# A change to a kernel

A Trainium2 kernel in raw Bass. Each change is traced through the code before it is run; then its result is given, and at the end why.

## The inputs

From the reference program:

~~~python
kernel_name = 'mk_perceiver_d4_seqx_r4_8d9d63'
~~~

The reference program's inputs, by name, type and shape:

~~~text
x: float32 [16, 64, 256]
ctx_1024: float32 [16, 1601, 256]
mask_Bx1x1xS2_fk0: float32 [16, 1, 1, 1601]
mask_BxS2_ik0: int32 [16, 1601]
L0_xattn_Wq: float32 [256, 256]
L0_xattn_bq: float32 [256]
L0_xattn_Wk: float32 [256, 256]
L0_xattn_bk: float32 [256]
L0_xattn_Wv: float32 [256, 256]
L0_xattn_bv: float32 [256]
L0_xattn_Wo: float32 [256, 256]
L0_xattn_bo: float32 [256]
L0_attn_qkv_w: float32 [768, 256]
L0_attn_proj_w: float32 [256, 256]
L0_attn_proj_b: float32 [256]
L0_attn_slopes: float32 [16]
L0_ffn_gate_w: float32 [64, 256]
L0_ffn_gate_bias: float32 [64]
L0_ffn_Wg: float32 [64, 176, 256]
L0_ffn_Wu: float32 [64, 176, 256]
L0_ffn_Wd: float32 [64, 256, 176]
L0_ffn_Sg: float32 [352, 256]
L0_ffn_Su: float32 [352, 256]
L0_ffn_Sd: float32 [256, 352]
L1_xattn_Wq: float32 [256, 256]
L1_xattn_bq: float32 [256]
L1_xattn_Wk: float32 [256, 256]
L1_xattn_bk: float32 [256]
L1_xattn_Wv: float32 [256, 256]
L1_xattn_bv: float32 [256]
L1_xattn_Wo: float32 [256, 256]
L1_xattn_bo: float32 [256]
L1_attn_Wq: float32 [256, 1024]
L1_attn_Wk: float32 [256, 1024]
L1_attn_Wv: float32 [256, 1024]
L1_attn_Wo: float32 [1024, 256]
L1_ffn_fast_b: float32 [16, 16]
L1_ffn_w_fc: float32 [1024, 256]
L1_ffn_w_proj: float32 [256, 1024]
L1_ffn_u: float32 [1024, 16]
L1_ffn_v: float32 [16, 256]
L1_ffn_gate: float32 []
L2_xattn_Wq: float32 [256, 256]
L2_xattn_bq: float32 [256]
L2_xattn_Wk: float32 [256, 256]
L2_xattn_bk: float32 [256]
L2_xattn_Wv: float32 [256, 256]
L2_xattn_bv: float32 [256]
L2_xattn_Wh: float32 [256, 256]
L2_xattn_bh: float32 [256]
L2_attn_lower_bound: float32 [256]
L2_attn_W_in: float32 [256, 768]
L2_attn_b_in: float32 [768]
L2_attn_W_out: float32 [256, 256]
L2_attn_b_out: float32 [256]
L2_attn_gamma: float32 [256]
L2_attn_beta: float32 [256]
L2_ffn_router_w: float32 [256, 14]
L2_ffn_w1: float32 [14, 256, 512]
L2_ffn_b1: float32 [14, 512]
L2_ffn_w2: float32 [14, 512, 256]
L2_ffn_b2: float32 [14, 256]
L3_xattn_Wq: float32 [256, 256]
L3_xattn_bq: float32 [256]
L3_xattn_Wk: float32 [256, 256]
L3_xattn_bk: float32 [256]
L3_xattn_Wv: float32 [256, 256]
L3_xattn_bv: float32 [256]
L3_xattn_Wo: float32 [256, 256]
L3_xattn_bo: float32 [256]
L3_attn_Wq: float32 [256, 256]
L3_attn_bq: float32 [256]
L3_attn_Wk: float32 [256, 256]
L3_attn_bk: float32 [256]
L3_attn_Wv: float32 [256, 256]
L3_attn_bv: float32 [256]
L3_ffn_W1: float32 [1024, 256]
L3_ffn_b1: float32 [1024]
L3_ffn_W2: float32 [256, 1024]
L3_ffn_b2: float32 [256]
L3_ffn_scale: float32 []
~~~

## The kernel

This version passes the check below. Parts that the changes do not touch are left out, as marked.

~~~python
from contextlib import ExitStack, contextmanager
import numpy as np
import concourse.bass as bass
from concourse import mybir
F32 = mybir.dt.float32
I32 = mybir.dt.int32
ALU = mybir.AluOpType
ACT = mybir.ActivationFunctionType
AX = mybir.AxisListType
P = 128
B, S, D = 16, 64, 256
TOK = B * S
TILES = TOK // P
KC = D // P
HALF = 512
CTX = 1601
HEADS = 16
PAIRS = HEADS // 2
# ... lines 19 to 23 left out
def stage(nc, names):
    sems = [nc.alloc_semaphore(f"{n}_{nc.next_id()}") for n in names.split()]
    with ExitStack() as mem:
        block = mem.enter_context(nc.Block())
        yield (block, *sems)
    nc.clear_and_free_semaphores(sems)
    nc.all_engine_barrier()
def spread(ap, shape):
    return ap.to_broadcast(list(shape))
class Net:
    def __init__(self, nc, dram, ctx):
        self.nc, self.dram = nc, dram
        self.ctx = ctx
        self.x = self.sb("x_tok", [P, TILES, D])
        self.xnT = self.sb("xnT", [P, KC, TOK])
        self.actT = self.sb("actT", [P, 8, TOK])
        self.ident = self.sb("ident", [P, P])
        self.stack2 = self.sb("stack2", [P, S])
        self.ones = self.sb("ones", [P, P])
        self.parity = self.sb("parity", [P, 14])
        self.eps = self.sb("eps", [P, 1])
        self.ps = [ctx.enter_context(nc.psum_tensor(f"bank{i}", [P, 1024], F32)) for i in range(4)]
    def sb(self, name, shape, dt=F32, ctx=None):
        return (ctx or self.ctx).enter_context(self.nc.sbuf_tensor(name, shape, dt))
    def bank(self, i):
        return self.ps[i // 2][:, (i % 2) * 512:(i % 2) * 512 + 512]
# ... lines 50 to 53 left out
        def _(sp):
            sp.dma_start(net.x[:], d["x"].rearrange("(t p) n -> p t n", p=P)).then_inc(loaded, 16)
            sp.dma_start(net.ident[:], d["ident"]).then_inc(loaded, 16)
            sp.dma_start(net.stack2[:], d["stack2"]).then_inc(loaded, 16)
            sp.dma_start(net.parity[:], d["parity"]).then_inc(loaded, 16)
            sp.wait_ge(loaded, 64)
        @block.vector
        def _(dve):
            nc.vector.memset(net.eps[:], EPS).then_inc(eps_set, 1)
            nc.vector.memset(net.ones[:], 1.0).then_inc(eps_set, 1)
            dve.wait_ge(eps_set, 2)
def norm(net, tag, src, gamma=None, beta=None):
    nc, d = net.nc, net.dram
    with ExitStack() as mem, stage(nc, "chain stats_ready std_ready xn_ready turned taken cols") as (
# ... lines 68 to 76 left out
            def _(sp):
                sp.dma_start(gb[:, 0:KC], d[gamma]).then_inc(cols, 16)
                sp.dma_start(gb[:, KC:2 * KC], d[beta]).then_inc(cols, 16)
# ... lines 80 to 107 left out
        def _(pe):
            for t in range(TILES):
                pe.wait_ge(xn_ready, t + 1)
                for c in range(KC):
                    last = nc.tensor.transpose(net.bank(t % 8)[:, c * P:(c + 1) * P],
                                               xn[:, t, c * P:(c + 1) * P], net.ident[:])
                last.then_inc(turned, 1)
def project(net, tag, w, bias, chunks=KC, extra=None, src=None, w_sb=None, out=None):
    nc, d = net.nc, net.dram
    src = src or net.actT
    with ExitStack() as mem, stage(nc, "w_in made added stored") as (block, w_in, made, added, stored):
        wsb = w_sb or net.sb(tag + "_w", [P, chunks, D], ctx=mem)
        brow = net.sb(tag + "_b", [1, D], ctx=mem)
        @block.sync
        def _(sp):
            if not w_sb:
                sp.dma_start(wsb[:], d[w].rearrange("(c p) n -> p c n", p=P)).then_inc(w_in, 16)
            if bias:
                sp.dma_start(brow[:], d[bias]).then_inc(w_in, 16)
            if out is not None:
                for t in range(TILES):
                    sp.wait_ge(added, t + 1)
                    sp.dma_start(out[t * P:(t + 1) * P, :], net.x[:, t, :]).then_inc(stored, 16)
                sp.wait_ge(stored, 16 * TILES)
        @block.tensor
        def _(pe):
            if bias or not w_sb:
                pe.wait_ge(w_in, 16 * (bool(bias) + (not w_sb)))
            for t in range(TILES):
                dst = net.bank(t % 8)[:, 0:D]
                if bias:
                    nc.tensor.matmul(dst, net.ones[0:1, :], brow[:], start=True, stop=False)
                for k, (a, b) in enumerate(extra(t) if extra else []):
                    nc.tensor.matmul(dst, a, b, start=(k == 0 and not bias), stop=False)
                for c in range(chunks):
                    last = nc.tensor.matmul(dst, src[:, c, t * P:(t + 1) * P], wsb[:, c, :],
                                            start=(c == 0 and not bias and not extra), stop=(c == chunks - 1))
                last.then_inc(made, 1)
        @block.vector
        def _(dve):
            for t in range(TILES):
                dve.wait_ge(made, t + 1)
                nc.vector.tensor_tensor(net.x[:, t, :], net.x[:, t, :], net.bank(t % 8)[:, 0:D],
                                        ALU.add).then_inc(added, 1)
def cross_attention(net, tag, wq, bq, wk, bk, wv, bv, mask=None):
    nc, d = net.nc, net.dram
    USES = 8 + 2 * PAIRS
    V_USE = 8
    SPLIT = 1024
    PART = [(0, SPLIT), (SPLIT, CTX)]
# ... lines 158 to 167 stand in the diff
        turn_free = (turn_free0, turn_free1)
        wts = net.sb(tag + "_w", [P, 3, KC, D], ctx=mem)
        cols = net.sb(tag + "_cols", [P, 2, KC], ctx=mem)
        bvb = net.sb(tag + "_bv", [P, D], ctx=mem)
        ctxT = net.sb(tag + "_ctx", [P, 2, KC, CTX], ctx=mem)
        kT = net.sb(tag + "_kT", [P, KC, CTX], ctx=mem)
        v = net.sb(tag + "_v", [P, 2, KEY_TILES, D], ctx=mem)
        prob = net.sb(tag + "_p", [P, RING, CTX], ctx=mem)
        probT = net.sb(tag + "_pT", [P, 2, KEY_TILES, P], ctx=mem)
        qb = net.sb(tag + "_q", [P, 2, KC, 8, S], ctx=mem)
        mbias = net.sb(tag + "_m", [P, 2, CTX], ctx=mem) if mask else None
        scrap = net.sb(tag + "_scrap", [P, 2], ctx=mem)
        part_max = net.sb(tag + "_mx", [P, RING, 2], ctx=mem)
# ... lines 181 to 187 stand in the diff
        outs = (net.bank(6), net.bank(7))
        def q_psum(u):
            return outs[u][:, 384:512].rearrange("p (c s) -> p c s", c=KC)
        def o_psum(u):
            return outs[u][:, 0:2 * P].rearrange("p (c e s) -> p c e s", c=KC, e=2)
        def score_use(hp):
            return (4 if hp < 2 else 8) + 2 * hp
        def batches(eng, one):
            with eng.Fori(0, B // 2 - 1) as i:
                one(i, 0, False)
                one(i, 1, False)
            one(B // 2 - 1, 0, False)
            one(B // 2 - 1, 1, True)
# ... lines 201 to 203 left out
        def _(sp):
            for n, w in enumerate((wq, wk, wv)):
                sp.dma_start(wts[:, n], d[w].rearrange("(c p) n -> p c n", p=P)).then_inc(w_in, 16)
            sp.dma_start(cols[:, 0], d[bq]).then_inc(bias_in, 16)
            sp.dma_start(cols[:, 1], d[bk]).then_inc(bias_in, 16)
            sp.dma_start(bvb[:], spread(d[bv], (P, D))).then_inc(bias_in, 16)
            def load_context(b, u):
                sp.dma_start(ctxT[:, u], d["ctxT"][bass.ds(b, 1)].rearrange("o c p n -> p (o c) n")).then_inc(ctx_in[u], 16)
            def load_mask(b, u):
                sp.dma_start((mbias[:, u].bitcast(I32) if mask == "mask_int" else mbias[:, u]),
                             spread(d[mask][bass.ds(b, 1)], (P, CTX))).then_inc(mask_in[u], 16)
# ... lines 215 to 218 left out
            with sp.Fori(0, B // 2 - 1) as i:
                for u in range(2):
# ... lines 221 to 223 left out
                    if mask:
                        sp.wait_ge(negmax_ready, b * PAIRS + PAIRS)
                        load_mask(b + 2, u)
        @block.tensor
        def _(pe):
# ... lines 229 to 232 left out
            def project_q(i, u):
                b = 2 * i + u
                pe.wait_ge(o_taken, 2 * b + 2)
# ... lines 236 to 239 left out
                last.then_inc(q_full, 1)
# ... lines 241 to 252 left out
            def project_v(i, u):
                b = 2 * i + u
                for g, (lo, hi) in enumerate(GROUPS):
                    slot = start_use(b, V_USE + g)
                    for t in range(lo, hi):
                        n = P if t < KEY_TILES - 1 else LAST_KEYS
                        for k in range(KC):
                            last = nc.tensor.matmul(slot[0:n, (t - lo) * D:(t - lo + 1) * D],
                                                    ctxT[:, u, k, t * P:t * P + n], wts[:, 2, k, :],
                                                    start=(k == 0), stop=(k == KC - 1))
                    last.then_inc(slot_full, 1)
            def scores(i, u, hp):
                b, c, j = 2 * i + u, hp // 4, hp % 4
                if hp == 0:
                    pe.wait_ge(q_ready, b * 16 + 16)
                if hp in (0, 4):
                    pe.wait_ge(kept, b * 4 + 2 * (hp // 4) + 2)
                for h, (lo, hi) in enumerate(PART):
                    slot = start_use(b, score_use(hp) + h)
                    for a in range(lo, hi, HALF):
                        z = min(a + HALF, hi)
                        last = nc.tensor.matmul(slot[:, a - lo:z - lo], qb[:, u, c, 2 * j:2 * j + 2, :], kT[:, c, a:z],
                                                start=True, stop=True)
# ... lines 276 to 290 stand in the diff
                for f in turn_free:
                    pe.wait_ge(f, b * 2 * PAIRS + 2 * hp + 3)
                if hp == 0:
                    for f in slot_free:
                        pe.wait_ge(f, b * (USES // 2) + V_USE // 2 + 3)
                for t in range(KEY_TILES):
                    n = P if t < KEY_TILES - 1 else LAST_KEYS
                    last = nc.tensor.matmul(outs[u][32 * j:32 * j + 32, c * P:(c + 1) * P],
                                            v[0:n, u, t, hp * 32:(hp + 1) * 32], probT[0:n, hp % 2, t, :],
                                            start=(t == 0), stop=(t == KEY_TILES - 1))
                last.then_inc(pv_done, 1)
            def one(i, u, last):
                nxt = following(i, u)
                for n in range(PAIRS):
# ... lines 305 to 326 left out
        def _(dve):
            dve.sem_inc(slot_free0, 1)
            dve.sem_inc(slot_free1, 1)
            dve.sem_inc(turn_free0, 1)
            dve.sem_inc(turn_free1, 1)
            dve.sem_inc(turn_full, 4 * RING)
            dve.sem_inc(pv_done, 2)
            dve.sem_inc(o_taken, 4)
# ... lines 335 to 359 left out
            def take_scores(i, u, hp):
# ... lines 361 to 364 left out
                for h, (lo, hi) in enumerate(PART):
                    use = score_use(hp) + h
                    dve.wait_ge(slot_full, b * USES + use + 1)
                    src, dst = slots[use % 2][:, 0:hi - lo], prob[:, s, lo:hi]
# ... lines 369 to 380 left out
            def take_turn(i, u, hp):
                b = 2 * i + u
                dve.wait_ge(pv_done, b * PAIRS + hp + 1)
                for g in (0, 1):
                    lo, hi = GROUPS[g]
# ... lines 386 to 391 left out
            def take_output(i, u):
# ... lines 393 to 397 left out
                nc.vector.scalar_tensor_tensor(net.actT[:, 0:KC, bass.ds(b * S, S)], o_psum(u)[:, :, 1],
                                               net.parity[:, 13:14], half_o[:], ALU.mult, ALU.add).then_inc(o_taken, 1)
# ... lines 400 to 425 left out
        def _(act):
            act.wait_ge(bias_in, 48)
            def take_k(i, u):
                b = 2 * i + u
                for c in range(KC):
                    for h, (lo, hi) in enumerate(PART):
                        use = 2 * c + h
                        act.wait_ge(slot_full, b * USES + use + 1)
                        nc.scalar.activation(kT[:, c, lo:hi], slots[use % 2][:, 0:hi - lo], ACT.Identity,
                                             bias=cols[:, 1, c:c + 1]).then_inc(slot_free[use % 2], 1)
                        act.wait_ge(slot_free[use % 2], b * (USES // 2) + use // 2 + 2)
                        act.sem_inc(kept, 1)
            def take_turn(i, u, hp):
                b = 2 * i + u
                act.wait_ge(pv_done, b * PAIRS + hp + 1)
                for g in (2, 3):
                    lo, hi = GROUPS[g]
                    n = P if g < 3 else LAST_KEYS
                    act.wait_ge(turn_full, 4 * RING + b * 4 * PAIRS + 4 * hp + g + 1)
                    nc.scalar.activation(probT[0:n, hp % 2, lo:hi, :].rearrange("p t n -> p (t n)"),
                                         turns[g % 2][0:n, 0:(hi - lo) * P], ACT.Copy).then_inc(turn_free[g % 2], 1)
            def exps(i, u, hp):
                s = hp % RING
# ... lines 449 to 508 stand in the diff
                    sp.dma_start(slopes[e * S:(e + 1) * S, :], spread(d["slopes"][e:e + 1], (S, PAIRS))).then_inc(tab_in, 16)
        @block.gpsimd
        def _(pool):
            nc.gpsimd.memset(o_bd[:], 0.0).then_inc(zeroed, 1)
# ... lines 513 to 611 stand in the diff
                for e in range(2):
# ... lines 613 to 632 stand in the diff
    with ExitStack() as mem, stage(nc, names) as (
            block, w_in, xb_ready, qk_full, qk_ready, v_full, v_ready, s_full, chain, p_ready, turned, pt_ready,
            o_full, added):
        w = net.sb(tag + "_w", [P, 3, KC, D], ctx=mem)
        cols = net.sb(tag + "_cols", [P, 2, KC], ctx=mem)
        bvb = net.sb(tag + "_bv", [P, D], ctx=mem)
        mask = net.sb(tag + "_mask", [P, P], ctx=mem)
        xb = net.sb(tag + "_xb", [P, KC, P], ctx=mem)
        qk = net.sb(tag + "_qk", [P, 2, KC, P], ctx=mem)
        v = net.sb(tag + "_v", [P, D], ctx=mem)
        sc = net.sb(tag + "_s", [P, P], ctx=mem)
        negmax = net.sb(tag + "_nm", [P, 1], ctx=mem)
        total = net.sb(tag + "_sum", [P, 2], ctx=mem)
        pT = net.sb(tag + "_pT", [P, P], ctx=mem)
        @block.sync
        def _(sp):
            for n, name in enumerate(("L3_attn_Wq", "L3_attn_Wk", "L3_attn_Wv")):
                sp.dma_start(w[:, n], d[name].rearrange("(c p) n -> p c n", p=P)).then_inc(w_in, 16)
            sp.dma_start(cols[:, 0], d["L3_attn_bq"]).then_inc(w_in, 16)
            sp.dma_start(cols[:, 1], d["L3_attn_bk"]).then_inc(w_in, 16)
            sp.dma_start(bvb[:], spread(d["L3_attn_bv"], (P, D))).then_inc(w_in, 16)
            sp.dma_start(mask[:], d["causal"]).then_inc(w_in, 16)
        @block.gpsimd
        def _(pool):
            with pool.Fori(0, TILES) as t:
                pool.wait_ge(v_full, t + 1)
                nc.gpsimd.tensor_copy(xb[:], net.xnT[:, :, bass.ds(t * P, P)]).then_inc(xb_ready, 1)
        @block.tensor
        def _(pe):
            pe.wait_ge(w_in, 112)
            with pe.Fori(0, TILES) as t:
                pe.wait_ge(xb_ready, t + 1)
                pe.wait_ge(added, t + 1)
# ... lines 666 to 673 left out
                last.then_inc(v_full, 1)
# ... lines 675 to 677 left out
                last.then_inc(s_full, 1)
                pe.wait_ge(p_ready, t + 1)
                nc.tensor.transpose(net.bank(4)[:, 0:P], sc[:], net.ident[:]).then_inc(turned, 1)
                pe.wait_ge(pt_ready, t + 1)
# ... lines 682 to 706 left out
        def _(act):
            act.wait_ge(w_in, 112)
            with act.Fori(0, TILES) as t:
                for n in range(2):
                    act.wait_ge(qk_full, 2 * t + n + 1)
                    for c in range(KC):
                        nc.scalar.activation(qk[:, n, c], net.bank(n)[:, c * P:(c + 1) * P], ACT.Identity,
                                             bias=cols[:, n, c:c + 1]).then_inc(qk_ready, 1)
# ... lines 715 to 748 left out
        def _(sp):
            sp.dma_start(w[:], d["gate_wT"].rearrange("(c p) n -> p c n", p=P)).then_inc(w_in, 16)
            sp.dma_start(gb[:], spread(d["gate_bias"], (P, E))).then_inc(w_in, 16)
            sp.dma_start(tri[:], spread(d["tri8"].unsqueeze(0), (P, G, G))).then_inc(w_in, 16)
# ... lines 753 to 766 left out
        def _(act):
            act.wait_ge(logits, 1)
            nc.scalar.activation(score[:].rearrange("p t e -> p (t e)"), net.bank(0), ACT.Sigmoid).then_inc(sig, 1)
# ... lines 770 to 824 left out
        def _(sp):
            sp.dma_start(w[:], d["router_w"].rearrange("(c p) n -> p c n", p=P)).then_inc(w_in, 16)
            sp.dma_start(tri[:], spread(d["tri14"].unsqueeze(0), (P, E, E))).then_inc(w_in, 16)
# ... lines 828 to 841 left out
        def _(act):
            act.wait_ge(shifted, 1)
            nc.scalar.activation(pr[:], pr[:], ACT.Exp).then_inc(ex, 1)
# ... lines 845 to 870 left out
def experts(net, tag, packed, tiles, rows, rwT, b2, gated):
    nc, d = net.nc, net.dram
    KINDS = 3 if gated else 2
    UNITS = 4
# ... lines 875 to 879 left out
    with ExitStack() as mem, stage(nc, names) as (
            block, w_in0, w_in1, b2_in, ring_full, act_done, up_done, h_ready, down_done, added):
        w_in = (w_in0, w_in1)
        w = net.sb(tag + "_w", [P, 2, WIDTH], ctx=mem)
# ... lines 884 to 890 left out
        def _(sp):
            sp.dma_start(b2s[0:rows, :], d[b2]).then_inc(b2_in, 16)
            for u in range(2):
                sp.dma_start(w[:, u], d[packed][u]).then_inc(w_in[u], 16)
            with sp.Fori(0, tiles // 2 - 1) as i:
                for u in range(2):
                    sp.wait_ge(down_done, 2 + 2 * (2 * i + u + 1))
                    sp.dma_start(w[:, u], d[packed][bass.ds(2 * i + 2 + u, 1)].rearrange("o p n -> p (o n)")).then_inc(w_in[u], 16)
        @block.tensor
        def _(pe):
# ... lines 901 to 911 left out
            with pe.Fori(0, tiles // 2) as i:
                for n in range(UNITS):
# ... lines 914 to 917 left out
                    for j in range(KINDS):
# ... lines 919 to 926 left out
                        if j < KINDS - 1:
                            for k in range(KC):
                                at = (o_u if j else 0) + k * P
# ... lines 930 to 978 left out
def ternary(net, tag, name, tiles, cols, out):
    nc, d = net.nc, net.dram
    MAGIC = 12582912.0
    with ExitStack() as mem, stage(nc, "w_in chain ready turned taken") as (block, w_in, chain, ready, turned, taken):
        w = net.sb(tag + "_raw", [P, tiles, cols], ctx=mem)
        q = net.sb(tag + "_q", [P, tiles, cols], ctx=mem)
        sc = net.sb(tag + "_sc", [P, tiles], ctx=mem)
        rs = net.sb(tag + "_rs", [P, tiles], ctx=mem)
        @block.sync
        def _(sp):
            sp.dma_start(w[:], d[name].rearrange("(t p) n -> p t n", p=P)).then_inc(w_in, 16)
# ... lines 990 to 1022 left out
        def _(act):
            for c in range(cols // P):
                for h in range(0, tiles, 4):
                    n = c * -(-tiles // 4) + h // 4
                    z = min(h + 4, tiles)
                    act.wait_ge(turned, n + 1)
                    nc.scalar.activation(out[:, c, h * P:z * P], net.bank(n % 8)[:, 0:(z - h) * P], ACT.Copy).then_inc(taken, 1)
def bit_hidden(net, tag, wfcT):
    nc, d = net.nc, net.dram
    R = 16
    with ExitStack() as mem, stage(nc, "w_in low low_taken made relu_done squared") as (
            block, w_in, low, low_taken, made, relu_done, squared):
        vT = net.sb(tag + "_v", [P, KC, R], ctx=mem)
# ... lines 1036 to 1042 left out
        def _(sp):
            sp.dma_start(vT[:], d["L1_ffn_vT"].rearrange("(c p) n -> p c n", p=P)).then_inc(w_in, 16)
            sp.dma_start(fbT[:], d["L1_ffn_fbT"]).then_inc(w_in, 16)
            sp.dma_start(uT[:], d["L1_ffn_uT"]).then_inc(w_in, 16)
            sp.dma_start(gate[:], spread(d["L1_ffn_gate"], (R, 1))).then_inc(w_in, 16)
# ... lines 1048 to 1066 left out
        def _(act):
            for n in range(16):
                act.wait_ge(made, n + 1)
                if n >= 2:
                    act.wait_ge(squared, n - 1)
                nc.scalar.activation(r[:, n % 2], net.bank(n % 8), ACT.Relu).then_inc(relu_done, 1)
# ... lines 1073 to 1086 left out
def scan_mixer(net, tag, y):
    nc, d = net.nc, net.dram
    names = "w_in made taken chain pchain u_ready p_ready out_ready turned y_taken"
    with ExitStack() as mem, stage(nc, names) as (
            block, w_in, made, taken, chain, pchain, u_ready, p_ready, out_ready, turned, y_taken):
        w = net.sb(tag + "_w", [P, KC, 6 * P], ctx=mem)
# ... lines 1093 to 1102 left out
        def at(buf, n):
# ... lines 1104 to 1107 left out
        def _(sp):
            sp.dma_start(w[:], d["L2_attn_W_in"].rearrange("(c p) n -> p c n", p=P)).then_inc(w_in, 16)
            sp.dma_start(bcols[:], d["L2_attn_b_in"]).then_inc(w_in, 16)
            sp.dma_start(lb[:], d["L2_attn_lb"]).then_inc(w_in, 16)
# ... lines 1112 to 1129 left out
        def _(act):
            act.wait_ge(w_in, 48)
            for n in range(12):
                c, tok = n // 2, slice((n % 2) * HALF, (n % 2 + 1) * HALF)
                act.wait_ge(made, n + 1)
                nc.scalar.activation(net.actT[:, c, tok], net.bank(n % 8), ACT.Silu if c < 2 else ACT.Sigmoid,
                                     bias=bcols[:, c:c + 1]).then_inc(taken, 1)
# ... lines 1137 to 1186 left out
def lora_hidden(net, tag, gm, e2):
    nc, d = net.nc, net.dram
    names = "w_in chain picked ev_made ev_taken e_ready c_made c_taken made taken g_made g_taken"
    R = 64
    with ExitStack() as mem, stage(nc, names) as (
            block, w_in, chain, picked, ev_made, ev_taken, e_ready, c_made, c_taken, made, taken, g_made, g_taken):
        w = net.sb(tag + "_w", [P, KC, 1024], ctx=mem)
        b1 = net.sb(tag + "_b1", [P, 8], ctx=mem)
        scale = net.sb(tag + "_scale", [R, 1], ctx=mem)
# ... lines 1196 to 1203 left out
        def _(sp):
            sp.dma_start(w[:], d["L3_ffn_W1T"].rearrange("(c p) n -> p c n", p=P)).then_inc(w_in, 16)
            sp.dma_start(b1[:], d["L3_ffn_b1"]).then_inc(w_in, 16)
            sp.dma_start(scale[:], spread(d["L3_ffn_scale"], (R, 1))).then_inc(w_in, 16)
            sp.dma_start(own[:], d["own_batch"]).then_inc(w_in, 16)
            sp.dma_start(m4[:], d["m4"]).then_inc(w_in, 16)
        @block.tensor
        def _(pe):
# ... lines 1212 to 1224 left out
            def product(c, tok, bank):
                for k in range(KC):
                    nc.tensor.matmul(bank, w[:, k, c * P:(c + 1) * P], net.xnT[:, k, tok], start=(k == 0), stop=False)
                flat = e1[:].rearrange("p i d -> p (i d)")
# ... lines 1229 to 1238 left out
        def _(act):
            act.wait_ge(w_in, 80)
            for n in range(16):
                act.wait_ge(made, n + 1)
                nc.scalar.activation(net.actT[:, n // 2, (n % 2) * HALF:(n % 2 + 1) * HALF], net.bank(n % 8), ACT.Gelu,
                                     bias=b1[:, n // 2:n // 2 + 1]).then_inc(taken, 1)
# ... lines 1245 to 1269 left out
def heads_reshaped(net, tag, scratch):
    nc, d = net.nc, net.dram
    names = "turned taken stored loaded turned_back taken_back"
    with ExitStack() as mem, stage(nc, names) as (block, turned, taken, stored, loaded, turned_back, taken_back):
# ... lines 1274 to 1276 left out
        def _(sp):
            for t in range(TILES):
                sp.wait_ge(taken, t + 1)
                for e in range(2):
                    sp.dma_start(scratch[2 * t + e].rearrange("h s f -> s h f"),
                                 a[e * S:(e + 1) * S, t, :].rearrange("p (h f) -> p h f", f=16)).then_inc(stored, 16)
            sp.wait_ge(stored, 32 * TILES)
            flat = scratch.rearrange("b h s f -> (b h s f)").rearrange("(t p n) -> p t n", p=P, n=D)
            sp.dma_start(r[:], flat).then_inc(loaded, 16)
# ... lines 1286 to 1299 left out
        def _(act):
            for t in range(TILES):
                act.wait_ge(turned, t + 1)
                nc.scalar.activation(a[:, t, :], net.bank(t)[:, 0:D], ACT.Copy).then_inc(taken, 1)
            for t in range(TILES):
                act.wait_ge(turned_back, t + 1)
                nc.scalar.activation(net.actT[:, 0:KC, t * P:(t + 1) * P],
                                     net.bank(t)[:, 0:D].rearrange("p (c n) -> p c n", c=KC), ACT.Copy).then_inc(taken_back, 1)
def program(nc, dram, out, only=None):
    with ExitStack() as ctx:
        net = Net(nc, dram, ctx)
        scratch = nc.dram_tensor("heads_scratch", (B, HEADS, S, 16), F32, kind="Internal").ap()
# ... lines 1312 to 1426 left out
        sel = np.zeros((tiles, P, P), f)
# ... lines 1428 to 1470 left out
    arrays, dram = {}, {}
    for name, v in arrange({k: np.asarray(v) for k, v in inputs.items()}).items():
        arrays["in_" + name] = v
        dram[name] = nc.dram_tensor("in_" + name, v.shape, mybir.dt.from_np(v.dtype), kind="ExternalInput").ap()
# ... lines 1475 to 1478 left out
~~~

## The check

Each version is built for the chip and then run in the instruction-level simulator with its race detector on. The run must end, and the outputs must be finite and agree with the reference within bounds. A version can fail by a data race, a semaphore race, a deadlock, NaN or inf, wrong values, a read of memory that it has not written, or a refusal by the build. The simulator fills memory that was never written with NaN and refuses most reads of bytes that still belong to an earlier tile.

## Change 1, to the kernel above

~~~diff
--- before.py
+++ after.py
@@ -158,10 +158,10 @@
     GROUPS = [(0, 4), (4, 8), (8, 12), (12, 13)]
     RING = 4
     names = ("w_in bias_in ctx_in0 ctx_in1 mask_in0 mask_in1 mask_ready slot_full slot_free0 slot_free1 turn_full "
-             "turn_free0 turn_free1 q_full q_ready negmax_ready exp_done rsum_ready diag_ready pv_done kept o_taken")
+             "turn_free0 turn_free1 q_full q_ready negmax_ready exp_done rsum_ready prob_ready pv_done kept o_taken")
     with ExitStack() as mem, stage(nc, names) as (
             block, w_in, bias_in, ctx_in0, ctx_in1, mask_in0, mask_in1, mask_ready, slot_full, slot_free0, slot_free1,
-            turn_full, turn_free0, turn_free1, q_full, q_ready, negmax_ready, exp_done, rsum_ready, diag_ready,
+            turn_full, turn_free0, turn_free1, q_full, q_ready, negmax_ready, exp_done, rsum_ready, prob_ready,
             pv_done, kept, o_taken):
         ctx_in, mask_in = (ctx_in0, ctx_in1), (mask_in0, mask_in1)
         slot_free = (slot_free0, slot_free1)
@@ -181,7 +181,6 @@
         negmax = net.sb(tag + "_nm", [P, RING], ctx=mem)
         sums = net.sb(tag + "_sum", [P, RING], ctx=mem)
         rsum = net.sb(tag + "_rs", [P, 2], ctx=mem)
-        diag = net.sb(tag + "_diag", [P, 2, P], ctx=mem)
         half_o = net.sb(tag + "_o", [P, KC, S], ctx=mem)
         slots = net.ps[0:2]
         turns = (net.bank(4), net.bank(5))
@@ -276,15 +275,14 @@
                     last.then_inc(slot_full, 1)
             def turn(i, u, hp, groups):
                 b = 2 * i + u
-                pe.wait_ge(diag_ready, b * PAIRS + hp + 1)
+                pe.wait_ge(prob_ready, b * PAIRS + hp + 1)
                 for g in groups:
                     lo, hi = GROUPS[g]
                     pe.wait_ge(turn_free[g % 2], b * 2 * PAIRS + 2 * hp + g // 2 + 1)
                     for t in range(lo, hi):
                         n = P if t < KEY_TILES - 1 else LAST_KEYS
-                        last = nc.tensor.matmul(turns[g % 2][0:n, (t - lo) * P:(t - lo + 1) * P],
-                                                prob[:, hp % RING, t * P:t * P + n], diag[:, hp % 2, :],
-                                                start=True, stop=True)
+                        last = nc.tensor.transpose(turns[g % 2][0:n, (t - lo) * P:(t - lo + 1) * P],
+                                                   prob[:, hp % RING, t * P:t * P + n], net.ident[:])
                     last.then_inc(turn_full, 1)
             def attend(i, u, hp):
                 b, c, j = 2 * i + u, hp // 4, hp % 4
@@ -449,60 +447,116 @@
                 act.wait_ge(negmax_ready, (2 * i + u) * PAIRS + hp + 1)
                 nc.scalar.activation(prob[:, s, :], prob[:, s, :], ACT.Exp, bias=negmax[:, s:s + 1],
                                      accum_out=sums[:, s:s + 1]).then_inc(exp_done, 1)
-            def diagonal(i, u, hp):
+            def normalise(i, u, hp):
                 act.wait_ge(rsum_ready, (2 * i + u) * PAIRS + hp + 1)
-                nc.scalar.activation(diag[:, hp % 2], net.ident[:], ACT.Copy,
-                                     scale=rsum[:, hp % 2:hp % 2 + 1]).then_inc(diag_ready, 1)
+                nc.scalar.activation(prob[:, hp % RING, :], prob[:, hp % RING, :], ACT.Copy,
+                                     scale=rsum[:, hp % 2:hp % 2 + 1]).then_inc(prob_ready, 1)
             def one(i, u, last):
                 nxt = following(i, u)
                 for n in range(PAIRS):
                     coming = (i, u, n + 1) if n < 7 else None if last else (*nxt, 0)
                     if coming:
                         exps(*coming)
+                        if n < 7:
+                            normalise(*coming)
                     if n == 6 and not last:
                         take_k(*nxt)
                     take_turn(i, u, n)
-                    if coming:
-                        diagonal(*coming)
+                    if coming and n == 7:
+                        normalise(*coming)
             take_k(0, 0)
             exps(0, 0, 0)
-            diagonal(0, 0, 0)
+            normalise(0, 0, 0)
             batches(act, one)
 def self_attention(net, tag, width, chunks, wts, extra_bias):
+    with ExitStack() as mem:
+        F = chunks * P
+        qT = net.sb(tag + "_qT", [P, chunks, TOK], ctx=mem)
+        kT = net.sb(tag + "_kT", [P, chunks, TOK], ctx=mem)
+        rotary(net, tag, chunks, wts, (qT, kT))
+        attend_batches(net, tag, width, chunks, wts[4], extra_bias, qT, kT)
+def rotary(net, tag, chunks, wts, outs):
     nc, d = net.nc, net.dram
+    UNITS = [(t, c, h) for t in range(2) for c in range(chunks) for h in range(2)]
+    with ExitStack() as mem, stage(nc, "wq_in wk_in tab_in full taken rotated") as (
+            block, wq_in, wk_in, tab_in, full, taken, rotated):
+        w = net.sb(tag + "_w", [P, 4, KC, chunks * P], ctx=mem)
+        tabs = net.sb(tag + "_rope", [P, 2, S], ctx=mem)
+        part = net.sb(tag + "_part", [P, 2, 2, HALF], ctx=mem)
+        @block.sync
+        def _(sp):
+            for n in range(4):
+                sp.dma_start(w[:, n], d[wts[n]].rearrange("(c p) n -> p c n", p=P)).then_inc((wq_in, wk_in)[n // 2], 16)
+            sp.dma_start(tabs[:], d[tag + "_rope"]).then_inc(tab_in, 16)
+        @block.tensor
+        def _(pe):
+            for n, (t, c, h) in enumerate(UNITS):
+                if c == h == 0:
+                    pe.wait_ge((wq_in, wk_in)[t], 32)
+                if n >= 4:
+                    pe.wait_ge(taken, 2 * (n - 3))
+                for r in range(2):
+                    for k in range(KC):
+                        last = nc.tensor.matmul(net.bank(2 * (n % 4) + r), w[:, 2 * t + r, k, c * P:(c + 1) * P],
+                                                net.xnT[:, k, h * HALF:(h + 1) * HALF], start=(k == 0), stop=(k == KC - 1))
+                last.then_inc(full, 1)
+        @block.vector
+        def _(dve):
+            dve.wait_ge(tab_in, 16)
+            for n, (t, c, h) in enumerate(UNITS):
+                dve.wait_ge(full, n + 1)
+                if n >= 2:
+                    dve.wait_ge(rotated, n - 1)
+                for r in range(2):
+                    nc.vector.tensor_tensor(part[:, n % 2, r].rearrange("p (b s) -> p b s", s=S),
+                                            net.bank(2 * (n % 4) + r).rearrange("p (b s) -> p b s", s=S),
+                                            spread(tabs[:, r:r + 1], (P, B // 2, S)), ALU.mult).then_inc(taken, 1)
+        @block.gpsimd
+        def _(pool):
+            for n, (t, c, h) in enumerate(UNITS):
+                pool.wait_ge(taken, 2 * n + 2)
+                nc.gpsimd.tensor_tensor(outs[t][:, c, h * HALF:(h + 1) * HALF], part[:, n % 2, 0], part[:, n % 2, 1],
+                                        ALU.add).then_inc(rotated, 1)
+def attend_batches(net, tag, width, chunks, wv, extra_bias, qT, kT):
+    nc, d = net.nc, net.dram
+    F = chunks * P
     N = chunks * S
-    names = ("w_in tab_in xb_ready proj_full rot q_ready k_ready v_full v_ready s_full soft p_ready turned "
-             "pt_ready o_full chain o_ready summed act_done zeroed bias_ready")
+    names = ("w_in tab_in xb_ready kb_ready q_ready s_full biased maxed soft p_ready turned pt_ready v_full v_ready "
+             "o_full o_ready added inverted summed act_done zeroed bias_ready")
     with ExitStack() as mem, stage(nc, names) as (
-            block, w_in, tab_in, xb_ready, proj_full, rot, q_ready, k_ready, v_full, v_ready, s_full, soft,
-            p_ready, turned, pt_ready, o_full, chain, o_ready, summed, act_done, zeroed, bias_ready):
-        F = chunks * P
-        w = net.sb(tag + "_w", [P, 5, KC, F], ctx=mem)
-        tabs = net.sb(tag + "_rope", [P, 2, S], ctx=mem)
+            block, w_in, tab_in, xb_ready, kb_ready, q_ready, s_full, biased, maxed, soft, p_ready, turned, pt_ready,
+            v_full, v_ready, o_full, o_ready, added, inverted, summed, act_done, zeroed, bias_ready):
+        w = net.sb(tag + "_wv", [P, KC, F], ctx=mem)
         xb = net.sb(tag + "_xb", [P, 2, KC, 2, S], ctx=mem)
-        rq = net.sb(tag + "_rq", [P, 4, chunks, S], ctx=mem)
-        q2 = net.sb(tag + "_q2", [P, chunks, S], ctx=mem)
-        qb = net.sb(tag + "_qb", [P, chunks, 2, S], ctx=mem)
-        kT = net.sb(tag + "_kT", [P, chunks, S], ctx=mem)
-        v2 = net.sb(tag + "_v", [P, F], ctx=mem)
+        qb = net.sb(tag + "_qb", [P, 2, chunks, 2, S], ctx=mem)
+        kb = net.sb(tag + "_kb", [P, 2, chunks, S], ctx=mem)
+        v2 = net.sb(tag + "_v", [P, 2, F], ctx=mem)
         bias = net.sb(tag + "_bias", [P, PAIRS, S], ctx=mem)
         slopes = net.sb(tag + "_slopes", [P, PAIRS], ctx=mem)
         dist = net.sb(tag + "_dist", [P, S], ctx=mem)
-        sc = net.sb(tag + "_s", [P, PAIRS, S], ctx=mem)
+        sc = net.sb(tag + "_s", [P, 2, PAIRS, S], ctx=mem)
         mx = net.sb(tag + "_mx", [P, PAIRS], ctx=mem)
         sums = net.sb(tag + "_sum", [P, PAIRS], ctx=mem)
         rs = net.sb(tag + "_rs", [P, PAIRS], ctx=mem)
         pT = net.sb(tag + "_pT", [P, PAIRS // 2, P], ctx=mem)
         o_bd = net.sb(tag + "_o", [P, PAIRS, 2, width // 2], ctx=mem)
-        rope_ps = [net.bank(i)[:, 0:N].rearrange("p (c s) -> p c s", s=S) for i in range(4)]
-        v_ps = net.ps[2]
-        s_ps, t_ps = net.bank(6), net.bank(7)
-        o_ps, a_ps = net.ps[0], net.bank(2)
+        t_ps = net.bank(7)
+        if width == P:
+            o_ps, v_ps, a_ps, s_ps = net.ps[0][:], net.ps[2][:], net.bank(3)[:, 0:N], net.bank(6)
+        else:
+            o_ps, v_ps, a_ps, s_ps = net.ps[2][:], net.bank(6)[:, 0:F], net.bank(6)[:, F:F + N], None
+        def inside(b):
+            return not isinstance(b, int) or 0 <= b < B
+        def steps(eng, step):
+            step(0, 0)
+            with eng.Fori(0, (B - 4) // 2) as i:
+                for u in range(2):
+                    step(2 * i + 1 + u, (1 + u) % 2)
+            for b in range(B - 3, B):
+                step(b, b % 2)
         @block.sync
         def _(sp):
-            for n, name in enumerate(wts):
-                sp.dma_start(w[:, n], d[name].rearrange("(c p) n -> p c n", p=P)).then_inc(w_in, 16)
-            sp.dma_start(tabs[:], d[tag + "_rope"]).then_inc(tab_in, 16)
+            sp.dma_start(w[:], d[wv].rearrange("(c p) n -> p c n", p=P)).then_inc(w_in, 16)
             sp.dma_start(dist[:], d[tag + "_dist"]).then_inc(tab_in, 16)
             if extra_bias == "alibi":
                 for e in range(2):
@@ -513,99 +567,104 @@
             with pool.Fori(0, B // 2) as i:
                 for u in range(2):
                     b = 2 * i + u
+                    pool.wait_ge(s_full, 1 + b)
+                    nc.gpsimd.tensor_copy(kb[:, u], kT[:, :, bass.ds(b * S, S)]).then_inc(kb_ready, 1)
                     pool.wait_ge(v_full, 1 + b)
                     for c in range(2):
                         nc.gpsimd.tensor_copy(xb[:, u, :, c, :], net.xnT[:, :, bass.ds(b * S, S)]).then_inc(xb_ready, 1)
         @block.tensor
         def _(pe):
-            pe.wait_ge(w_in, 80)
-            with pe.Fori(0, B // 2) as i:
-                for u in range(2):
-                    b = 2 * i + u
-                    pe.wait_ge(xb_ready, 2 * b + 2)
-                    pe.wait_ge(act_done, b + 1)
-                    for n in range(4):
-                        for c in range(chunks):
-                            for k in range(KC):
-                                last = nc.tensor.matmul(rope_ps[n][:, c], w[:, n, k, c * P:(c + 1) * P],
-                                                        xb[:, u, k, 0, :], start=(k == 0), stop=(k == KC - 1))
-                        last.then_inc(proj_full, 1)
-                    for h in range(0, F, HALF):
-                        z = min(h + HALF, F)
-                        for k in range(KC):
-                            last = nc.tensor.matmul(v_ps[:, h:z], xb[:, u, k], w[:, 4, k, h:z],
-                                                    start=(k == 0), stop=(k == KC - 1))
-                    last.then_inc(v_full, 1)
-                    pe.wait_ge(q_ready, 2 * b + 2)
-                    pe.wait_ge(k_ready, b + 1)
-                    for hp in range(PAIRS):
-                        c, r = hp * width // P, hp * width % P
-                        dst = s_ps[:, hp * S:(hp + 1) * S] if width == P else net.bank(r // width)[:, c * S:(c + 1) * S]
-                        last = nc.tensor.matmul(dst, qb[r:r + width, c], kT[r:r + width, c],
-                                                start=True, stop=True)
-                    last.then_inc(s_full, 1)
-                    pe.wait_ge(p_ready, b + 1)
-                    for j in range(PAIRS // 2):
-                        last = nc.tensor.transpose(t_ps[:, j * P:(j + 1) * P],
-                                                   sc[:, 2 * j:2 * j + 2].rearrange("p h s -> p (h s)"), net.ident[:])
-                    last.then_inc(turned, 1)
-                    pe.wait_ge(pt_ready, b + 1)
-                    pe.wait_ge(v_ready, b + 1)
-                    for hp in range(PAIRS):
-                        r = S * (hp % 2)
-                        at = (hp % 2) * 512 + (hp // 2) * width
-                        last = nc.tensor.matmul(o_ps[:, at:at + width], pT[r:r + S, hp // 2],
-                                                v2[r:r + S, hp * width:(hp + 1) * width], start=True, stop=True)
-                    last.then_inc(o_full, 1)
-                    pe.wait_ge(o_ready, 2 * b + 2)
-                    flat = o_bd[:].rearrange("p h e f -> p (h e f)")
-                    for c in range(chunks):
-                        last = nc.tensor.matmul(a_ps[:, c * S:(c + 1) * S], flat[:, c * P:(c + 1) * P], net.stack2[:],
-                                                start=True, stop=True)
-                    last.then_inc(summed, 1)
+            def scores(b, u):
+                pe.wait_ge(q_ready, 2 * b + 2)
+                pe.wait_ge(kb_ready, b + 1)
+                pe.wait_ge(biased, 2 * b + 2)
+                for hp in range(PAIRS):
+                    c, r = hp * width // P, hp * width % P
+                    dst = s_ps[:, hp * S:(hp + 1) * S] if width == P else net.bank(r // width)[:, c * S:(c + 1) * S]
+                    last = nc.tensor.matmul(dst, qb[r:r + width, u, c], kb[r:r + width, u, c], start=True, stop=True)
+                last.then_inc(s_full, 1)
+            def values(b, u):
+                pe.wait_ge(xb_ready, 2 * b + 2)
+                pe.wait_ge(v_ready, b + 1)
+                for h in range(0, F, HALF):
+                    z = min(h + HALF, F)
+                    for k in range(KC):
+                        last = nc.tensor.matmul(v_ps[:, h:z], xb[:, u, k], w[:, k, h:z], start=(k == 0), stop=(k == KC - 1))
+                last.then_inc(v_full, 1)
+            def add_up(b):
+                pe.wait_ge(o_ready, 2 * b + 4)
+                pe.wait_ge(act_done, b + 1)
+                flat = o_bd[:].rearrange("p h e f -> p (h e f)")
+                for c in range(chunks):
+                    last = nc.tensor.matmul(a_ps[:, c * S:(c + 1) * S], flat[:, c * P:(c + 1) * P], net.stack2[:],
+                                            start=True, stop=True)
+                last.then_inc(summed, 1)
+            def step(b, u):
+                pe.wait_ge(p_ready, b + 1)
+                pe.wait_ge(pt_ready, b + 1)
+                for j in range(PAIRS // 2):
+                    last = nc.tensor.transpose(t_ps[:, j * P:(j + 1) * P],
+                                               sc[:, u, 2 * j:2 * j + 2].rearrange("p h s -> p (h s)"), net.ident[:])
+                last.then_inc(turned, 1)
+                if inside(b - 1):
+                    add_up(b - 1)
+                if inside(b + 1):
+                    scores(b + 1, 1 - u)
+                    values(b + 1, 1 - u)
+                pe.wait_ge(pt_ready, b + 2)
+                pe.wait_ge(v_ready, b + 2)
+                pe.wait_ge(o_ready, 2 * b + 2)
+                for hp in range(PAIRS):
+                    r = S * (hp % 2)
+                    at = (hp % 2) * 512 + (hp // 2) * width
+                    last = nc.tensor.matmul(o_ps[:, at:at + width], pT[r:r + S, hp // 2],
+                                            v2[r:r + S, u, hp * width:(hp + 1) * width], start=True, stop=True)
+                last.then_inc(o_full, 1)
+            pe.wait_ge(w_in, 16)
+            scores(0, 0)
+            values(0, 0)
+            steps(pe, step)
+            add_up(B - 1)
         @block.vector
         def _(dve):
-            dve.sem_inc(act_done, 1)
-            dve.sem_inc(v_full, 2)
-            dve.wait_ge(tab_in, 64 if extra_bias == "alibi" else 32)
-            dve.wait_ge(zeroed, 1)
+            for sem, count in ((act_done, 1), (pt_ready, 1), (v_ready, 1), (s_full, 2), (v_full, 2), (o_full, 2),
+                               (turned, 2), (biased, 2), (o_ready, 2)):
+                dve.sem_inc(sem, count)
+            dve.wait_ge(tab_in, 48 if extra_bias == "alibi" else 16)
             for hp in range(PAIRS):
                 if extra_bias == "alibi":
                     nc.vector.tensor_scalar(bias[:, hp], dist[:], slopes[:, hp:hp + 1], None, ALU.mult).then_inc(bias_ready, 1)
                 else:
                     nc.vector.tensor_copy(bias[:, hp], dist[:]).then_inc(bias_ready, 1)
-            with dve.Fori(0, B) as b:
-                for n in range(4):
-                    dve.wait_ge(proj_full, 4 * b + n + 1)
-                    nc.vector.tensor_tensor(rq[:, n], rope_ps[n], spread(tabs[:, n % 2:n % 2 + 1], (P, chunks, S)),
-                                            ALU.mult).then_inc(rot, 1)
-                dve.wait_ge(rot, 5 * b + 4)
-                nc.vector.tensor_tensor(q2[:], rq[:, 0], rq[:, 1], ALU.add).then_inc(rot, 1)
-                nc.vector.tensor_tensor(kT[:], rq[:, 2], rq[:, 3], ALU.add).then_inc(k_ready, 1)
-                dve.wait_ge(s_full, b + 1)
-                dve.wait_ge(bias_ready, PAIRS)
+            def shift_scores(b, u):
+                dve.wait_ge(turned, b + 1)
+                dve.wait_ge(s_full, b + 3)
                 if width == P:
-                    nc.vector.tensor_tensor(sc[:], s_ps.rearrange("p (h s) -> p h s", s=S), bias[:],
-                                            ALU.add).then_inc(chain, 2)
+                    nc.vector.tensor_tensor(sc[:, u], s_ps.rearrange("p (h s) -> p h s", s=S), bias[:],
+                                            ALU.add).then_inc(biased, 2)
                 else:
                     for t in range(2):
                         s4 = net.ps[t][:].rearrange("p (j n) -> p j n", j=2)[:, :, 0:chunks * S]
-                        sel = [z.rearrange("p (c t j) s -> p t j c s", c=chunks, t=2)[:, t] for z in (sc[:], bias[:])]
+                        sel = [z.rearrange("p (c t j) s -> p t j c s", c=chunks, t=2)[:, t] for z in (sc[:, u], bias[:])]
                         nc.vector.tensor_tensor(sel[0], s4.rearrange("p j (c s) -> p j c s", s=S), sel[1],
-                                                ALU.add).then_inc(chain, 1)
-                dve.wait_ge(chain, 5 * b + 2)
-                nc.vector.tensor_reduce(mx[:], sc[:], AX.X, ALU.max).then_inc(chain, 1)
-                dve.wait_ge(chain, 5 * b + 3)
-                nc.vector.tensor_tensor(sc[:], sc[:], spread(mx[:].unsqueeze(2), (P, PAIRS, S)), ALU.subtract).then_inc(soft, 1)
+                                                ALU.add).then_inc(biased, 1)
+                dve.wait_ge(biased, 2 * b + 4)
+                nc.vector.tensor_reduce(mx[:], sc[:, u], AX.X, ALU.max).then_inc(maxed, 1)
+                dve.wait_ge(maxed, b + 1)
+                nc.vector.tensor_tensor(sc[:, u], sc[:, u], spread(mx[:].unsqueeze(2), (P, PAIRS, S)),
+                                        ALU.subtract).then_inc(soft, 1)
+            def step(b, u):
+                dve.wait_ge(turned, b + 3)
+                nc.vector.tensor_copy(pT[:].rearrange("p j n -> p (j n)"), t_ps).then_inc(pt_ready, 1)
                 dve.wait_ge(p_ready, b + 1)
-                nc.vector.tensor_reduce(sums[:], sc[:], AX.X, ALU.add).then_inc(chain, 1)
-                dve.wait_ge(chain, 5 * b + 4)
-                nc.vector.reciprocal(rs[:], sums[:]).then_inc(chain, 1)
-                dve.wait_ge(turned, b + 1)
-                nc.vector.tensor_copy(pT[:].rearrange("p j n -> p (j n)"), t_ps).then_inc(pt_ready, 1)
-                dve.wait_ge(chain, 5 * b + 5)
-                dve.wait_ge(o_full, b + 1)
-                o5 = o_ps[:].rearrange("p (b n) -> p b n", b=2)[:, :, 0:4 * width]\
+                nc.vector.tensor_reduce(sums[:], sc[:, u], AX.X, ALU.add).then_inc(added, 1)
+                dve.wait_ge(added, b + 1)
+                nc.vector.reciprocal(rs[:], sums[:]).then_inc(inverted, 1)
+                if inside(b + 1):
+                    shift_scores(b + 1, 1 - u)
+                dve.wait_ge(inverted, b + 1)
+                dve.wait_ge(o_full, b + 3)
+                o5 = o_ps.rearrange("p (b n) -> p b n", b=2)[:, :, 0:4 * width]\
                     .rearrange("p b (j e f) -> p b j e f", j=4, e=2)
                 bd = o_bd[:].rearrange("p (j b) e f -> p b j e f", b=2)
                 r5 = rs[:].rearrange("p (j b) -> p b j", b=2)
@@ -613,20 +672,44 @@
                     r = slice(e * S, (e + 1) * S)
                     nc.vector.tensor_tensor(bd[r, :, :, e, :], o5[r, :, :, e, :],
                                             spread(r5[r].unsqueeze(3), (S, 2, 4, width // 2)), ALU.mult).then_inc(o_ready, 1)
+            dve.wait_ge(zeroed, 1)
+            dve.wait_ge(bias_ready, PAIRS)
+            shift_scores(0, 0)
+            steps(dve, step)
         @block.scalar
         def _(act):
-            with act.Fori(0, B) as b:
-                act.wait_ge(rot, 5 * b + 5)
+            def queries(b, u):
+                act.wait_ge(s_full, b + 1)
                 for e in range(2):
-                    nc.scalar.activation(qb[:, :, e, :], q2[:], ACT.Copy,
-                                         scale=net.parity[:, 2 * (width // P) + e:2 * (width // P) + e + 1]).then_inc(q_ready, 1)
+                    at = 2 * (width // P) + e
+                    nc.scalar.activation(qb[:, u, :, e, :], qT[:, :, bass.ds(b * S, S)], ACT.Copy,
+                                         scale=net.parity[:, at:at + 1]).then_inc(q_ready, 1)
+            def values(b, u):
+                act.wait_ge(o_full, b + 1)
                 act.wait_ge(v_full, b + 3)
-                nc.scalar.activation(v2[:], v_ps[:, 0:F], ACT.Copy).then_inc(v_ready, 1)
+                nc.scalar.activation(v2[:, u], v_ps[:, 0:F], ACT.Copy).then_inc(v_ready, 1)
+            def exps(b, u):
                 act.wait_ge(soft, b + 1)
-                nc.scalar.activation(sc[:], sc[:], ACT.Exp).then_inc(p_ready, 1)
+                nc.scalar.activation(sc[:, u], sc[:, u], ACT.Exp).then_inc(p_ready, 1)
+            def output(b):
                 act.wait_ge(summed, b + 1)
                 nc.scalar.activation(net.actT[:, 0:chunks, bass.ds(b * S, S)],
-                                     a_ps[:, 0:N].rearrange("p (c s) -> p c s", s=S), ACT.Copy).then_inc(act_done, 1)
+                                     a_ps.rearrange("p (c s) -> p c s", s=S), ACT.Copy).then_inc(act_done, 1)
+            def step(b, u):
+                if inside(b - 1):
+                    output(b - 1)
+                if inside(b + 1):
+                    exps(b + 1, 1 - u)
+                    values(b + 1, 1 - u)
+                if inside(b + 2):
+                    queries(b + 2, u)
+            queries(0, 0)
+            queries(1, 1)
+            exps(0, 0)
+            values(0, 0)
+            steps(act, step)
+            output(B - 1)
+            act.wait_ge(act_done, B + 1)
 def causal_attention(net, tag):
     nc, d = net.nc, net.dram
     names = "w_in xb_ready qk_full qk_ready v_full v_ready s_full chain p_ready turned pt_ready o_full added"
~~~

### Trace

1. Diff, in order.
 - Cross names: `diag_ready` becomes `prob_ready`; `diag` buffer dropped.
 - `turn`: matmul against `diag` becomes a transpose of `prob` with `net.ident`.
 - ACT: `diagonal` becomes `normalise`, which scales `prob[:, hp % RING]` in place; its place moves before `take_turn` for n < 7.
 - `self_attention` is split into `rotary` (8 banks, `part`, `taken`, `rotated`) and `attend_batches`.
 - `attend_batches`: double-buffered `qb`, `kb`, `v2`, `sc`; new PSUM map; new initial counts; software-pipelined `step` on PE, DVE, ACT.

2. Cross: who writes `prob` before the transpose? ACT runs exp, DVE makes `rsum`, ACT runs `normalise` after `rsum_ready` >= hp+1 and increments `prob_ready`; PE waits `prob_ready` >= b*8+hp+1. The value is the scaled row transposed, equal to the former product with a diagonal. For the last tile n = 1601-1536 = 65 output partitions, fp32 in and out, which the PSUM rule on transposes admits.

3. Cross: can the early `normalise(n+1)` deadlock before `take_turn(n)`? `normalise(n+1)` needs `rsum_ready`, from DVE after `exp_done(n+1)`. Of `turn_full`, DVE's `take_turn(n)` needs only groups 0 and 1; those do not need ACT's copy of groups 2 and 3 of the same pair. DVE's `one` is left out, so its order is not fully checkable; no printed cycle appears.

4. Rotary, chunks 8: 32 units. PE at n = 4 waits `taken` >= 2, both multiplies of unit 0; at n = 31 it waits 56, units 0..27. Bank 2*(n%4)+r is therefore free. DVE at n = 2 waits `rotated` >= 1, so `part` slot 0 has been summed. Pool waits 2n+2. `wq_in`, `wk_in` reach 32 each, `tab_in` 16. The sum in0+in1 with `tabs` rows 0 and 1 matches the old `rq` pairs. Pool reads only SBUF. Closed.

5. Space at chunks 8: `qT` and `kT` 64 KiB, `w` 32 KiB, `part` 8 KiB, base about 49 KiB, near 154 KiB; the attend stage is similar. Cross attention already holds over 115 KiB above the same base. Closed.

6. Loop cover: `step(0, 0)`, Fori of 6 trips gives b = 1..12, then 13, 14, 15. Parities are 1, 0, then 1, 0, 1. `inside(b + 1)` drops b = 16 and `inside(b + 2)` drops 16 and 17. Complete.

7. Counts. `s_full` starts at 2: `queries(b)` waits b+1, so scores of b-2 are done before `qb[u]` is rewritten; Pool's `kb` the same. `biased` starts at 2: `scores(b)` waits 2b+2, shift of b-1 done. `shift_scores(b)` waits `turned` >= b+1, transposes of b-2 done, and `s_full` >= b+3. `o_full` >= b+1 in ACT `values(b)` covers the reads of `v2[u]` by b-2. `o_ready` >= 2b+2 before the output matmuls covers the DVE reads of b-1; `add_up(b)` waits 2b+4. DVE's write of `o_bd` for b follows `o_full` >= b+3, which PE reaches after `add_up(b-1)`. `pT`: DVE waited `o_full` >= b+2 in the previous step. All hold.

8. Do initial increments mix with later ones? PE's first `s_full` needs `biased` >= 2, which DVE posts after its own `s_full`. PE's first `v_full` comes after `scores(0)`, which needs `biased` >= 2, posted by DVE after its own `v_full`; ACT's `values(0)` needs `v_full` >= 3, the initial 2 and PE's first. `act_done` >= 1 comes before `output(0)`, which needs `summed`. No ambiguous wait.

9. Deadlock, middle b = 5: PE needs `p_ready` 6 (ACT step 4), `add_up(4)` needs DVE step 4, `scores(6)` needs `queries(6)` (ACT step 4) and shift of 5 (DVE step 4). DVE step 5 needs `scores(6)`, issued before the output matmuls. No cycle. End: `add_up(15)`, `output(15)`, `act_done` 17. Closed.

10. PSUM map for width P: o in banks 0,1, a in 3, v in 4,5, s in 6, t in 7: disjoint. For the other width (chunks 2, F = 256, N = 128): scores in 0..3, o in 4,5, t in 7, and `net.bank(6)[:, 0:F], net.bank(6)[:, F:F + N]`: v and a share bank 6. The Trainium skill says in its PSUM page that a TensorE write and a ScalarE read in one bank and quadrant collide even at disjoint columns, so these accesses need order by bank.

11. Is PE's `values(b+1)` ordered after ACT's `output(b-1)` read of `a_ps`? In `step(b)`, PE runs `add_up(b-1)`, then `scores(b+1)`, `values(b+1)`. Take b = 5. `values(6, ·)` waits `xb_ready` >= 14, which Pool makes after values of 4, and `v_ready` >= 7, which is 1 plus ACT values 0..5. ACT's `values(5)` is in its step 4, ahead of `output(4)` in step 5. `scores(6)` waits `q_ready` 14 (`queries(6)`, ACT step 4) and `biased` 14 (DVE shift of 5). None is posted by `output(4)`. `act_done` reports it, and PE waits that at `add_up(5)`, in the next step. So PE writes columns 0:256 of bank 6 while ACT may read columns 256:384.

12. The opposite pair: `add_up(b-1)` against ACT's `values(b)` reading `v_ps`. PE `step(b)` waits `p_ready` >= b+1, posted by `exps(b)` before `values(b)` on ACT; `pt_ready` and `o_ready` of b-1 come from DVE. `v_ready` >= b+2 is waited only after `add_up`. This pair is unordered too.

13. Is the narrow branch used? The caller is left out; the branch is kept, and rewritten, with its own score layout and parity columns, which points to use. By contrast `project_q` waits `o_taken` although q and o occupy disjoint columns of a bank, so bank order mattered in the passing code.

14. Forecast: data values, counts and liveness hold; the fault expected first is the unordered PE write and ACT read in bank 6, steps 11 and 12, provided the narrow width runs and the detector judges by bank. Should it pass, the riskiest access is `values(b + 1, 1 - u)` beside `output(b - 1)`, saved only by disjoint columns.

Verdict before the run: it fails with a data race (chance of passing: 33 in 100).

### Result

The version failed with a data race.

~~~text
PsumBankConflict: PSUM bank conflict (core 0): PE WRITE(bank3) and the earlier Activation READ(bank3) both use PSUM bank 6, partitions 0-31, and nothing orders them: the earlier instruction is Activation instruction #618 and engine PE is only synchronized with Activation instructions through #617.
Prior Instruction I-4354 : ACT Activation wait:S[v_full_3867]>=4 out=[dt.float32@a0_v_set+256:[[512, 128], [1, 256]]] in=[dt.float32@bank3_set:[[1024, 128], [1, 256]], 0, 1, 0] func=ActivationFunctionType.Copy  update:S[v_ready_3868]++1
Current Instruction I-3999 :  PE Matmult wait:S[act_done_3874]>=R[PE_tmp_3996] out=[dt.float32@bank3_set+256:[[1024, 128], [1, 64]]] in=[dt.float32@stack2_set:[[64, 128], [1, 64]], dt.float32@a0_o_set:[[256, 128], [1, 128]]] start_tensor_calc=True stop_tensor_calc=True tile_size=(128, 128) tile_position=(0, 0) 
~~~

## Trying a fix

Step 12 found it: PE's `stack2` matmul from `add_up(b - 1)` meets ACT's `v_full` >= 4 read, `values(1)`; `v_ready` posts its end. PE must wait for `v_ready` >= b + 2 before `add_up`. Step 11's mirror needs `act_done` >= b + 1 before `values(b + 1)`.

~~~diff
--- before.py
+++ after.py
@@ -607,11 +607,12 @@
                                                sc[:, u, 2 * j:2 * j + 2].rearrange("p h s -> p (h s)"), net.ident[:])
                 last.then_inc(turned, 1)
+                pe.wait_ge(v_ready, b + 2)
                 if inside(b - 1):
                     add_up(b - 1)
                 if inside(b + 1):
                     scores(b + 1, 1 - u)
+                    pe.wait_ge(act_done, b + 1)
                     values(b + 1, 1 - u)
                 pe.wait_ge(pt_ready, b + 2)
-                pe.wait_ge(v_ready, b + 2)
                 pe.wait_ge(o_ready, 2 * b + 2)
                 for hp in range(PAIRS):
~~~

Both orders in bank 6 are now waited for. ACT's `values(b)` needs only PE work of steps b-2 and b-1, and `output(b - 1)` needs the `summed` that `add_up(b - 1)` has just posted, so neither wait closes a cycle. `act_done` starts at 1, which serves step 0; the last `add_up` follows `v_ready` >= 17. The risk left is a second fault, in cross attention or another stage, that this stop hid. Chance of passing: 84 in 100.

The patched version passed the check.

The pass bears out the forecast; the patched version was not run on a chip. It cures bank 6 in both directions, though no run tested either wait alone. At the wide width `v_ps` and `a_ps` lie in different banks, so both waits also add order there that the fault does not need. Given up are `add_up(b - 1)` beside `values(b)`, and `values(b + 1)` and the output matmuls behind it beside `output(b - 1)`; the double buffers and the pipeline stay.

## Why change 1 failed

The deciding rule comes from the Trainium skill's PSUM page: order two engines by bank and quadrant, even for disjoint columns. Before the change `v_ps` lay in banks 4 and 5 and `a_ps` in bank 2, and PE waited `act_done` >= b + 1 before each batch. The page measured wrong reads and status 1004 when such accesses overlap, so a chip is exposed too (not run).

The trace in hindsight. The forecast was right. Step 12 decided it; step 11 holds as well, as its mirror.

Steps 13 and 14 rested on a left-out caller. The message settles that the narrow branch runs, since its write lands at column 256 of `bank3_set`, and that the detector judges by bank.

Step 3 rested partly on the left-out DVE order; the patched version passed with the early `normalise` in place, so no deadlock came of it there.

To carry over. When a change packs two PSUM results into one bank, check every access to one of them against every access to the other by a different engine, read or write, by bank and quadrant. A semaphore posted by an earlier instruction on an engine does not cover the access after it.
